# A change to a kernel

A Trainium2 kernel in raw Bass. Each change is traced through the code before it is run; then its result is given, and at the end why.

## The inputs

From the reference program:

~~~python
kernel_name = 'mk_macaron_d1_jaxref_r8_24705e'
_drawn_inputs = setup_inputs
def setup_inputs(seed: int=0):
    np.random.seed(seed)
    _w = jnp.asarray
    def _L0_attn_setup():
        import jax, jax.numpy as jnp
        import numpy as np
        D_MODEL = 128
        D_INNER = 256
        D_STATE = 16
        DT_RANK = 64
        D_CONV = 4
        EPS = 1e-05
        B_SZ, L = (2, 256)
        def _silu(x):
            return x * jax.nn.sigmoid(x)
        key = jax.random.key(seed)
        ks = jax.random.split(key, 8)
        s = 0.02
        inp = {'x': jax.random.normal(ks[0], (B_SZ, L, D_MODEL), jnp.float32), 'in_proj_w': jax.random.normal(ks[1], (D_MODEL, 2 * D_INNER), jnp.float32) * s, 'conv_w': jax.random.normal(ks[2], (D_INNER, 1, D_CONV), jnp.float32) * s, 'conv_b': jnp.zeros((D_INNER,), jnp.float32), 'x_proj_w': jax.random.normal(ks[3], (D_INNER, DT_RANK + 2 * D_STATE), jnp.float32) * s, 'dt_proj_w': jax.random.normal(ks[4], (DT_RANK, D_INNER), jnp.float32) * s, 'dt_proj_b': jax.random.normal(ks[5], (D_INNER,), jnp.float32) * s, 'A_log': jnp.log(jnp.broadcast_to(jnp.arange(1, D_STATE + 1, dtype=jnp.float32), (D_INNER, D_STATE))), 'D': jnp.ones((D_INNER,), jnp.float32), 'out_proj_w': jax.random.normal(ks[6], (D_INNER, D_MODEL), jnp.float32) * s, 'norm_w': jnp.ones((D_MODEL,), jnp.float32)}
        return inp
    _L0_attn_in = _L0_attn_setup()
    def _L0_ffn_setup():
        import jax, jax.numpy as jnp
        import numpy as np
        TOP_K = 2
        key = jax.random.key(seed)
        k0, k1, k2, k3 = jax.random.split(key, 4)
        B, T, C, E, F = (4, 256, 128, 8, 512)
        x = jax.random.normal(k0, (B, T, C), dtype=jnp.float32)
        gate_w = jax.random.normal(k1, (C, E), dtype=jnp.float32) * 0.02
        w1 = jax.random.normal(k2, (E, C, F), dtype=jnp.float32) * 0.02
        w2 = jax.random.normal(k3, (E, F, C), dtype=jnp.float32) * 0.02
        return {'x': x, 'gate_w': gate_w, 'w1': w1, 'w2': w2}
    _L0_ffn_in = _L0_ffn_setup()
    _d = {'L0_attn_x': _L0_attn_in['x'], 'L0_attn_in_proj_w': _L0_attn_in['in_proj_w'], 'L0_attn_conv_w': _L0_attn_in['conv_w'], 'L0_attn_conv_b': _L0_attn_in['conv_b'], 'L0_attn_x_proj_w': _L0_attn_in['x_proj_w'], 'L0_attn_dt_proj_w': _L0_attn_in['dt_proj_w'], 'L0_attn_dt_proj_b': _L0_attn_in['dt_proj_b'], 'L0_attn_A_log': _L0_attn_in['A_log'], 'L0_attn_D': _L0_attn_in['D'], 'L0_attn_out_proj_w': _L0_attn_in['out_proj_w'], 'L0_attn_norm_w': _L0_attn_in['norm_w'], 'L0_ffn_gate_w': _L0_ffn_in['gate_w'], 'L0_ffn_w1': _L0_ffn_in['w1'], 'L0_ffn_w2': _L0_ffn_in['w2']}
    _x0 = _d['L0_attn_x']
    _d['L0_attn_x'] = jax.random.normal(jax.random.fold_in(jax.random.key(seed), 1), (16, 256, 128), dtype=_x0.dtype)
    del _x0
    return _d
def setup_inputs(seed=0):
    import zlib
    import numpy as np
    out = dict(_drawn_inputs(seed))
    spreads = {'L0_attn_conv_b': (0.0, 0.8), 'L0_attn_D': (1.0, 0.6), 'L0_attn_norm_w': (1.0, 0.6)}
    factors = {'L0_attn_in_proj_w': 8.0,
     'L0_attn_conv_w': 8.0,
     'L0_attn_x_proj_w': 8.0,
     'L0_attn_dt_proj_w': 8.0,
     'L0_attn_dt_proj_b': 8.0,
     'L0_attn_A_log': 8.0,
     'L0_attn_out_proj_w': 8.0}
    for name, (base, spread) in spreads.items():
        noise = np.random.default_rng([zlib.crc32(name.encode()), seed]).standard_normal(out[name].shape)
        drawn = base * np.exp(spread * noise) if base else spread * noise
        out[name] = jnp.asarray(drawn.astype(out[name].dtype))
    for name, factor in factors.items():
        out[name] = (out[name] * factor).astype(out[name].dtype)
    return out
~~~

## The kernel

This version passes the check below. Parts that the changes do not touch are left out, as marked.

~~~python
import concourse.bass as bass
from concourse import mybir
from contextlib import ExitStack
F32 = mybir.dt.float32
F32R = mybir.dt.float32r
BF16 = mybir.dt.bfloat16
I32 = mybir.dt.int32
U32 = mybir.dt.uint32
ALU = mybir.AluOpType
ACT = mybir.ActivationFunctionType
P = 128
BATCH, SEQ, C = 16, 256, 128
E, F = 8, 512
DI, NST, RANK, TAPS = 256, 16, 64, 4
W_CHUNK = 2
EPS = 1e-5
RSQRT_GUESS = float(0x5F3759DF)
TILES = BATCH * SEQ // P
PAIR_TILES = 4
PAIRS = TILES // PAIR_TILES
SEQ_TILES = SEQ // P
TOK = PAIR_TILES * P
KF = F // P
HALVES = DI // P
XP = RANK + 2 * NST
BC = 2 * NST
UNITS = NST // 2
UNIT = 2 * HALVES * SEQ
FIRST_FULL, END_FULL, LAST = 2, PAIRS - 1, PAIRS + 1
SEQ_START = (1, 15)
TRANSPOSE, CONV, GATE, XPROJ, DTPROJ = range(5)
UNIT0 = 6
SCAN_LAG, SUM_LAG = 1, 3
YFIN = UNIT0 + UNITS + SUM_LAG
OUTP = YFIN + 1
SEQ_END = OUTP + 1
FRONT_PLACES = (TRANSPOSE, CONV, GATE, XPROJ, DTPROJ, *range(UNIT0, UNIT0 + UNITS), OUTP)
class Stages:
    def __init__(self, j, ffn1, ssm, ffn2, next_route):
        self.j, self.ffn1, self.ssm, self.ffn2 = j, ffn1, ssm, ffn2
        order = sorted([(e, 0, e) for e in range(E) if ffn1] + [(e + 1.5, 1, e) for e in range(E) if ffn2])
        self.steps = [(s, e) for _, s, e in order]
        lead = 0 if ffn1 else 2
        self.l1 = {2 * (i + lead): i for i in range(len(self.steps))}
        self.l2 = {slot + 3: i for slot, i in self.l1.items()}
        self.combine = {slot + 4: i for slot, i in self.l1.items()}
        self.routes = [(0, 2, 1, -2)] if ffn2 else []
        self.seq_norm = None
        if ffn1:
            last = [slot for slot, i in self.l1.items() if self.steps[i][0] == 0][-1]
            self.seq_norm = last + 5
            if next_route:
                self.routes.append((last + 2, last + 3, 0, 1))
        ends = [max(self.combine) + 1] + ([SEQ_START[1] + SEQ_END + 1] if ssm else [])
        self.slots = max(ends + [r[1] + 3 for r in self.routes] + [self.seq_norm + 1 if ffn1 else 0])
        full = not isinstance(j, int)
        self.ffn_before = 16 * j - 16 if full or j > 0 and j < LAST and j != 1 else {0: 0, 1: 8, LAST: 16 * PAIRS - 8}[j]
        self.routes_before = 2 * j - 1 if full or 0 < j < PAIRS and j != 1 else {0: 1, 1: 2, PAIRS: 14, LAST: 15}[j]
        self.seqs_before = 2 * j - 2 if full or j else 0
        self.front_before = 2 * self.routes_before + len(FRONT_PLACES) * self.seqs_before
        order = []
        for slot in range(self.slots):
            for r, (_, at, _, _) in enumerate(self.routes):
                if slot == at:
                    order.append(("rows", r))
                if slot == at + 1:
                    order.append(("logits", r))
            order += [(at, q) for q, at in self.seq_tasks(slot) if at in FRONT_PLACES]
        self.front_at = {use: n for n, use in enumerate(order)}
    def seq_tasks(self, slot):
        if not self.ssm:
            return []
        return [(q, slot - SEQ_START[q]) for q in range(2) if 0 <= slot - SEQ_START[q] <= SEQ_END]
    def front(self, *use):
        return self.front_before + self.front_at[use]
    def pair(self, stage):
        return self.j - (2 if stage else 0)
def some(count):
    return not isinstance(count, int) or count > 0
def macaron_mamba_moe(nc, x, in_proj_w, conv_w, conv_b, x_proj_w, dt_proj_w, dt_proj_b, A_log, D,
                      out_proj_w, norm_w, gate_w, w1, w2, out):
    ctx = ExitStack()
    with ctx:
        def sb(name, shape, dt=F32):
            return ctx.enter_context(nc.sbuf_tensor(name, shape, dt))
        def ps(name, shape):
            return ctx.enter_context(nc.psum_tensor(name, shape, F32))
        def sem(name):
            return ctx.enter_context(nc.semaphore(name))
# ... lines 90 to 103 left out
        d_sb = sb("d_sb", [P, HALVES])
        alog_sb = sb("alog_sb", [P, HALVES, NST])
        a_sb = sb("a_sb", [P, HALVES, NST])
        xproj_sb = sb("xproj_sb", [P, HALVES, XP])
        xbc_sb = sb("xbc_sb", [P, HALVES, 3, BC])
        dtproj_sb = sb("dtproj_sb", [RANK, DI])
        outproj_sb = sb("outproj_sb", [P, HALVES, C])
        ident = sb("ident", [P, P])
        pick = sb("pick", [3 * BC, BC, P], BF16)
        expert_ids = sb("expert_ids", [P, E])
# ... lines 114 to 128 left out
        logits = sb("logits", [P, PAIR_TILES, E])
# ... lines 130 to 153 left out
        NDA = 4
        dA = sb("dA", [P, NDA, 2, HALVES, SEQ])
        w1_sb = dA[:, :, :, :, :].rearrange("p u n h t -> p (u n h t)").rearrange("p (e f) -> p e f", e=E)
        NDBU = 3
        dBu = sb("dBu", [P, NDBU, 2, HALVES, SEQ])
        state = sb("state", [P, 2, 2, HALVES, SEQ])
        cs = sb("cs", [P, 2, 2, SEQ])
        prod = sb("prod", [P, 2, 2, HALVES, SEQ])
        yskip = sb("yskip", [P, HALVES, SEQ])
        yT = sb("yT", [P, HALVES, SEQ])
        hP = ps("hP", [P, 2, 2, TOK])
        oP = ps("oP", [P, PAIR_TILES, C])
        front = ps("front", [P, TOK])
        bP = ps("bP", [P, 2, SEQ])
        yP = ps("yP", [P, HALVES, SEQ])
        x0_in = sem("x0_in")
        x_in = sem("x_in")
# ... lines 171 to 173 left out
        w1_split = sem("w1_split")
        small_in = sem("small_in")
        ident_ready = sem("ident_ready")
        ident_zero = sem("ident_zero")
        a_exp_ready = sem("a_exp_ready")
        a_ready = sem("a_ready")
        ssm_weights_ready = sem("ssm_weights_ready")
        route_rows_ready = sem("route_rows_ready")
        seq_rows_ready = sem("seq_rows_ready")
        lnT_ready = sem("lnT_ready")
        front_full = sem("front_full")
        front_read = sem("front_read")
# ... lines 186 to 194 left out
        dA_ready = sem("dA_ready")
        bc3_ready = sem("bc3_ready")
        b_full = sem("b_full")
        b_read = sem("b_read")
        scan_done = sem("scan_done")
        prod_ready = sem("prod_ready")
        prod_done = sem("prod_done")
        sum_done = sem("sum_done")
        y_ready = sem("y_ready")
        out_done = sem("out_done")
        block = ctx.enter_context(nc.Block())
        SMALL_DMAS = 11
        def iterations(eng, body):
            body(Stages(0, True, False, False, True))
            body(Stages(1, True, True, False, True))
            with eng.Fori(FIRST_FULL, END_FULL) as j:
                body(Stages(j, True, True, True, True))
            body(Stages(PAIRS - 1, True, True, True, False))
            body(Stages(PAIRS, False, True, True, False))
            body(Stages(LAST, False, False, True, False))
        @block.sync
        def _(sp):
            sp.dma_start(x_all[:, 0:PAIR_TILES, :], x_rows[:, 0:PAIR_TILES, :]).then_inc(x0_in, 16)
            sp.dma_start(gate_sb[:, :], gate_w).then_inc(gate_in, 16)
            for c in range(E // W_CHUNK):
                es = slice(c * W_CHUNK, (c + 1) * W_CHUNK)
                sp.dma_start(w1_sb[:, es, :], w1[es].rearrange("e c f -> c e f")).then_inc(w1_in[c], 16)
                sp.dma_start(w2_sb[:, es, :, :], w2[es].rearrange("e (k p) c -> p e k c", p=P)).then_inc(w2_in[c], 16)
            sp.dma_start(x_all[:, PAIR_TILES:, :], x_rows[:, PAIR_TILES:, :]).then_inc(x_in, 16)
            def body(st):
                if st.ffn2:
                    sp.wait_ge(combined, st.ffn_before + len(st.steps))
                    t = st.pair(1) * PAIR_TILES
                    sp.dma_start(out_rows[:, bass.ds(t, PAIR_TILES), :],
                                 x_all[:, bass.ds(t, PAIR_TILES), :]).then_inc(out_done, 16)
            iterations(sp, body)
            sp.wait_ge(out_done, 16 * PAIRS)
        @block.gpsimd
        def _(pool):
            pool.memset(ident[:, :], 0.0).then_inc(ident_zero, 1)
            pool.wait_ge(ident_zero, 1)
            pool.affine_select(out=ident[:, :], in_=ident[:, :], compare_op=ALU.not_equal, fill=1.0,
                               base=0, pattern=[[-1, P]], channel_multiplier=1).then_inc(ident_ready, 1)
            pool.iota(expert_ids[:, :], [[1, E]], base=0, channel_multiplier=0,
                      allow_small_or_imprecise_dtypes=True).then_inc(ident_ready, 1)
            def body(st):
                for slot in range(st.slots):
                    for q, at in st.seq_tasks(slot):
                        if UNIT0 <= at - SCAN_LAG < UNIT0 + UNITS:
                            k = at - SCAN_LAG - UNIT0
                            u = (st.seqs_before + q) * UNITS + k
                            pool.wait_ge(scan_done, u + 1)
                            pool.wait_ge(front_read, st.front(UNIT0 + k, q) + 1)
                            if some(u - 1):
                                pool.wait_ge(sum_done, u - 1)
                            pool.tensor_tensor(prod[:, k % 2], state[:, k % 2],
                                               cs[:, k % 2].unsqueeze(2).broadcast_to([P, 2, HALVES, SEQ]),
                                               ALU.mult).then_inc(prod_ready, 1)
                            pool.wait_ge(prod_ready, u + 1)
                            pool.tensor_tensor(prod[:, k % 2, 0], prod[:, k % 2, 0], prod[:, k % 2, 1],
                                               ALU.add).then_inc(prod_done, 1)
            iterations(pool, body)
        @block.scalar
        def _(act):
            act.dma_start(inproj_sb[:, :], in_proj_w).then_inc(small_in, 16)
            act.dma_start(taps_sb[:, :, :], conv_w.rearrange("d o k -> (o d) k").partition_broadcast(P)).then_inc(small_in, 16)
            act.dma_start(normw_sb[:, :], norm_w.rearrange("(p o) -> p o", o=1)).then_inc(small_in, 16)
            with nc.allow_non_contiguous_dma(reason="vectors of 256 over partitions"):
                act.dma_start(convb_sb[:, :], conv_b.rearrange("(h p) -> p h", p=P)).then_inc(small_in, 16)
                act.dma_start(dtb_sb[:, :], dt_proj_b.rearrange("(h p) -> p h", p=P)).then_inc(small_in, 16)
                act.dma_start(d_sb[:, :], D.rearrange("(h p) -> p h", p=P)).then_inc(small_in, 16)
            act.dma_start(alog_sb[:, :, :], A_log.rearrange("(h p) n -> p h n", p=P)).then_inc(small_in, 16)
            act.dma_start(xproj_sb[:, :, :], x_proj_w.rearrange("(h p) n -> p h n", p=P)).then_inc(small_in, 16)
            act.dma_start(dtproj_sb[:, :], dt_proj_w).then_inc(small_in, 16)
            act.dma_start(outproj_sb[:, :, :], out_proj_w.rearrange("(h p) n -> p h n", p=P)).then_inc(small_in, 16)
            act.dma_start(xbc_sb[:, :, 0, :], x_proj_w[:, RANK:XP].rearrange("(h p) n -> p h n", p=P)).then_inc(small_in, 16)
            act.wait_ge(small_in, 16 * SMALL_DMAS)
            act.preload_act_table_set("natural_log_exp_and_others")
            act.activation(a_sb[:, :, :], alog_sb[:, :, :], ACT.Exp).then_inc(a_exp_ready, 1)
            def router_exp(r):
                act.preload_act_table_set("natural_log_exp_and_others")
                act.wait_ge(gap_ready, r + 1)
                act.activation(top_exp[:, :], top_gap[:, :], ACT.Exp).then_inc(gap_exp_ready, 1)
            def body(st):
                if isinstance(st.j, int) and st.j == 1:
                    act.wait_ge(a_ready, 1)
                for slot in range(st.slots):
                    if slot in st.l1:
                        i = st.l1[slot]
                        f = st.ffn_before + i
                        act.preload_act_table_set("gelu_and_others")
                        if some(f - 1):
                            act.wait_ge(o_full, f - 1)
                        for g in range(2):
                            act.wait_ge(h_full, 2 * f + g + 1)
                            act.activation(hT[:, i % 2, 2 * g:2 * g + 2, :], hP[:, g], ACT.Gelu).then_inc(gelu_done, 1)
                    for r, (_, at, _, _) in enumerate(st.routes):
                        if slot == at + 2:
                            router_exp(st.routes_before + r)
                    for q, at in st.seq_tasks(slot):
                        m = st.seqs_before + q
                        if at == CONV:
                            act.preload_act_table_set("silu_and_others")
                            act.wait_ge(front_full, st.front(at, q) + 1)
                            if some(m - 1):
                                act.wait_ge(y_ready, m - 1)
                            for h in range(HALVES):
                                ins = act.activation(xi[:, q, h, :], front[:, h * SEQ:(h + 1) * SEQ], ACT.Silu,
                                                     bias=convb_sb[:, h:h + 1])
                            ins.then_inc(front_read, 1)
                        if at == GATE:
                            act.preload_act_table_set("silu_and_others")
                            act.wait_ge(front_full, st.front(at, q) + 1)
                            act.activation(sres[:, q, :, :], front[:, :].rearrange("p (h t) -> p h t", h=HALVES),
                                           ACT.Silu).then_inc(front_read, 1)
                        if at == DTPROJ + 1:
                            act.preload_act_table_set("natural_log_exp_and_others")
                            act.wait_ge(sp_arg, 2 * m + 1)
                            act.activation(ez[:, :, :], zneg[:, :, :], ACT.Exp).then_inc(sp_act, 1)
                            act.wait_ge(sp_arg, 2 * m + 2)
                            act.activation(lnz[:, :, :], ez1[:, :, :], ACT.Ln).then_inc(sp_act, 1)
                        if UNIT0 <= at < UNIT0 + UNITS:
                            k = at - UNIT0
                            if k % 2 == 0:
                                act.preload_act_table_set("natural_log_exp_and_others")
                                if k == 0:
                                    act.wait_ge(delta_ready, m + 1)
                                for kk in (k, k + 1):
                                    u = m * UNITS + kk
                                    if some(u - NDA + 1):
                                        act.wait_ge(scan_done, u - NDA + 1)
                                    for n in range(2):
                                        for h in range(HALVES):
                                            ins = act.activation(dA[:, kk % NDA, n, h, 1:SEQ], delta[:, h, 1:SEQ], ACT.Exp,
                                                                 scale=a_sb[:, h, 2 * kk + n:2 * kk + n + 1])
                                    ins.then_inc(dA_ready, 1)
                            u = m * UNITS + k
                            act.wait_ge(front_full, st.front(at, q) + 1)
                            if some(u - 1):
                                act.wait_ge(prod_done, u - 1)
                            act.activation(cs[:, k % 2], front[:, :].rearrange("p (n t) -> p n t", n=2),
                                           ACT.Copy).then_inc(front_read, 1)
            router_exp(0)
            iterations(act, body)
        @block.vector
        def _(dve):
            def rsqrt(dst, src, eps):
                n = slice(0, src.shape[1])
                dve.tensor_scalar(rs_in[:, n], src, eps, None, ALU.add)
                dve.drain()
                dve.tensor_scalar(rs_int[:, n], rs_in[:, n].bitcast(I32), 1, None, ALU.logical_shift_right)
                dve.tensor_scalar(rs_half[:, n], rs_in[:, n], -0.5, None, ALU.mult)
                dve.drain()
                dve.tensor_scalar(dst.bitcast(I32), rs_int[:, n], -1.0, RSQRT_GUESS, ALU.mult, ALU.add)
                dve.drain()
                for _ in range(3):
# ... lines 351 to 353 left out
                    dve.drain()
                    dve.scalar_tensor_tensor(dst, rs_t[:, n], 1.5, dst, ALU.add, ALU.mult)
                    dve.drain()
            def mean_and_var(t0, n):
                dve.drain()
                for i in range(n):
                    dve.bn_stats(stats[:, i, :], x_all[:, bass.ds(t0 + i, 1), :].squeeze(1))
                dve.drain()
                for i in range(n):
                    dve.bn_aggr(moments[:, i, :], stats[:, i, :])
                dve.drain()
            def normalise(t0):
                mean_and_var(t0, PAIR_TILES)
                rsqrt(rstd[:, :], moments[:, :, 1], EPS)
                for i in range(PAIR_TILES):
                    ins = dve.tensor_scalar(route_rows[:, i, :], x_all[:, bass.ds(t0 + i, 1), :].squeeze(1),
                                            moments[:, i, 0:1], rstd[:, i:i + 1], ALU.subtract, ALU.mult)
                ins.then_inc(route_rows_ready, 1)
            def normalise_seqs(t0):
                xs = x_all[:, bass.ds(t0, PAIR_TILES), :]
                mean_and_var(t0, PAIR_TILES)
                rsqrt(rstd[:, :], moments[:, :, 1], EPS)
                dve.tensor_tensor(rms_in[:, :], rstd[:, :], rstd[:, :], ALU.mult)
                for i in range(PAIR_TILES):
                    dve.tensor_scalar(lrow[:, i, :], x_all[:, bass.ds(t0 + i, 1), :].squeeze(1),
                                      moments[:, i, 0:1], rstd[:, i:i + 1], ALU.subtract, ALU.mult)
                dve.drain()
                dve.tensor_tensor(rms_in[:, :], rms_in[:, :], moments[:, :, 1], ALU.mult)
                dve.tensor_tensor(xs, xs, lrow[:, :, :], ALU.add)
                dve.drain()
                rsqrt(rstd2[:, :], rms_in[:, :], EPS)
                for i in range(PAIR_TILES):
                    ins = dve.tensor_scalar(seq_rows[:, i, :], lrow[:, i, :], rstd2[:, i:i + 1], None, ALU.mult)
                ins.then_inc(seq_rows_ready, 1)
            def take_rows(s, use):
                dve.wait_ge(front_full, use + 1)
                dve.tensor_copy(lnT_hi[s][:, :], front[:, :])
                dve.tensor_copy(lnT[:, :], front[:, :]).then_inc(front_read, 1)
                dve.drain()
                dve.tensor_tensor(lnT_lo[s][:, :], lnT[:, :], lnT_hi[s][:, :].bitcast(F32), ALU.subtract).then_inc(lnT_ready, 1)
            def route(s, r, use):
                dve.wait_ge(front_full, use + 1)
                dve.tensor_copy(logits[:, :, :].rearrange("p t e -> p (t e)"),
                                front[:, 0:PAIR_TILES * E]).then_inc(front_read, 1)
                dve.drain()
                for i in range(PAIR_TILES):
                    dve.max(top[:, i, :], logits[:, i, :])
                dve.drain()
                dve.tensor_tensor(top_gap[:, :], top[:, :, 1], top[:, :, 0], ALU.subtract).then_inc(gap_ready, 1)
                for i in range(PAIR_TILES):
                    dve.max_index(top_at[:, i, :], top[:, i, :], logits[:, i, :])
                dve.drain()
                dve.tensor_copy(top_atf[:, :, :], top_at[:, :, 0:2])
                dve.wait_ge(gap_exp_ready, r + 1)
                dve.tensor_scalar(top_sum[:, :], top_exp[:, :], 1.0, None, ALU.add)
                dve.drain()
                dve.reciprocal(top_sum[:, :], top_sum[:, :])
                dve.drain()
                dve.tensor_scalar(top_w[:, :, 0], top_sum[:, :], 0.5, None, ALU.mult)
                dve.scalar_tensor_tensor(top_w[:, :, 1], top_exp[:, :], 0.5, top_sum[:, :], ALU.mult, ALU.mult)
                full = [P, PAIR_TILES, E]
                for k in range(2):
                    dve.tensor_tensor(onehot[:, k], expert_ids[:, :].unsqueeze(1).broadcast_to(full),
                                      top_atf[:, :, k:k + 1].broadcast_to(full), ALU.is_equal)
                dve.drain()
                for k in range(2):
                    dve.tensor_tensor(onehot[:, k], onehot[:, k], top_w[:, :, k:k + 1].broadcast_to(full), ALU.mult)
                dve.drain()
                dve.tensor_tensor(combine_w[s][:, :, :], onehot[:, 0], onehot[:, 1], ALU.add)
                dve.drain()
            def split_w1(c):
                es = slice(c * W_CHUNK, (c + 1) * W_CHUNK)
                dve.wait_ge(w1_in[c], 16)
                dve.tensor_copy(w1_hi[:, es, :], w1_sb[:, es, :])
                dve.drain()
                dve.tensor_tensor(w1_lo[:, es, :], w1_sb[:, es, :], w1_hi[:, es, :].bitcast(F32),
                                  ALU.subtract).then_inc(w1_split, 1)
# ... lines 431 to 434 left out
            dve.wait_ge(ident_ready, 2)
            route(0, 0, 1)
            for c in range(1, E // W_CHUNK):
                split_w1(c)
            dve.drain()
            def ssm_weights():
                dve.wait_ge(small_in, 16 * SMALL_DMAS)
                dve.tensor_scalar(inproj_sb[:, :], inproj_sb[:, :], normw_sb[:, 0:1], None, ALU.mult)
                dve.memset(xnT[:, 0:TAPS - 1], 0.0)
                dve.memset(dA[:, :, :, :, 0:1], 0.0)
                dve.drain()
                for k in range(TAPS):
                    dve.tensor_tensor(convw_sb[:, k, :], inproj_sb[:, 0:DI], taps_sb[:, :, k], ALU.mult)
                dve.tensor_copy(resw_sb[:, :], inproj_sb[:, DI:])
                for part in (1, 2):
                    dve.tensor_copy(xbc_sb[:, :, part, :], xbc_sb[:, :, 0, :])
                dve.wait_ge(ident_ready, 2)
                for part in range(3):
                    r = slice(part * BC, (part + 1) * BC)
                    dve.tensor_copy(pick[r], ident[r, r].unsqueeze(2).broadcast_to([BC, BC, P]))
                dve.drain()
                dve.wait_ge(a_exp_ready, 1)
                dve.tensor_scalar(a_sb[:, :, :], a_sb[:, :, :], -1.0, None, ALU.mult).then_inc(a_ready, 1)
            def body(st):
                if isinstance(st.j, int) and st.j == 0:
                    dve.wait_ge(x_in, 16)
                for slot in range(st.slots):
                    if slot in st.combine:
                        i = st.combine[slot]
                        s, e = st.steps[i]
                        t0 = st.pair(s) * PAIR_TILES
# ... lines 466 to 468 left out
                        for t in range(PAIR_TILES):
                            xt = x_all[:, bass.ds(t0 + t, 1), :].squeeze(1)
                            ins = dve.scalar_tensor_tensor(xt, oP[:, t, :], combine_w[s][:, t, e:e + 1], xt,
                                                           ALU.mult, ALU.add)
                        ins.then_inc(combined, 1)
                    for r, (norm, at, s, ahead) in enumerate(st.routes):
                        if slot == norm:
                            normalise((st.j + ahead) * PAIR_TILES)
                        if slot == at + 1:
                            take_rows(s, st.front("rows", r))
                        if slot == at + 2:
                            route(s, st.routes_before + r, st.front("logits", r))
                    if slot == st.seq_norm:
                        normalise_seqs(st.j * PAIR_TILES)
                    for q, at in st.seq_tasks(slot):
                        m = st.seqs_before + q
                        t0 = (st.j - 1) * PAIR_TILES + q * SEQ_TILES
                        xs = x_all[:, bass.ds(t0, SEQ_TILES), :]
# ... lines 487 to 504 left out
                        if at == DTPROJ + 1:
                            dve.wait_ge(front_full, st.front(DTPROJ, q) + 1)
                            for h in range(HALVES):
                                ins = dve.tensor_scalar(z[:, h, :], front[:, h * SEQ:(h + 1) * SEQ],
                                                        dtb_sb[:, h:h + 1], None, ALU.add)
                            ins.then_inc(front_read, 1)
                            dve.drain()
                            dve.scalar_tensor_tensor(zneg[:, :, :], z[:, :, :], -1.0, z[:, :, :], ALU.mult,
                                                     ALU.min).then_inc(sp_arg, 1)
                            dve.wait_ge(sp_act, 2 * m + 1)
                            dve.tensor_scalar(ez1[:, :, :], ez[:, :, :], 1.0, None, ALU.add).then_inc(sp_arg, 1)
                            dve.drain()
                            dve.scalar_tensor_tensor(ez[:, :, :], ez1[:, :, :], -1.0, ez[:, :, :], ALU.add, ALU.subtract)
                            dve.drain()
                            dve.wait_ge(sp_act, 2 * m + 2)
                            dve.tensor_tensor(lnz[:, :, :], lnz[:, :, :], ez[:, :, :], ALU.subtract)
                            dve.drain()
                            if some(m):
                                dve.wait_ge(dA_ready, m * UNITS)
                            dve.scalar_tensor_tensor(delta[:, :, :], z[:, :, :], 0.0, lnz[:, :, :], ALU.max,
                                                     ALU.add).then_inc(delta_ready, 1)
                            dve.drain()
                            dve.tensor_tensor(udx[:, :, :], delta[:, :, :], xi[:, q, :, :], ALU.mult)
                            dve.drain()
                        if UNIT0 <= at < UNIT0 + UNITS:
                            k = at - UNIT0
                            shape = [P, 2, HALVES, SEQ]
                            u = m * UNITS + k
                            dve.wait_ge(b_full, u + 1)
                            if some(u - NDBU + 1):
# ... lines 535 to 537 left out
                        if UNIT0 <= at - SCAN_LAG < UNIT0 + UNITS:
                            k = at - SCAN_LAG - UNIT0
                            u = m * UNITS + k
                            dve.wait_ge(b_read, u + 1)
                            dve.wait_ge(dA_ready, u + 1)
                            if some(u - 1):
                                dve.wait_ge(prod_done, u - 1)
                            dve.tensor_tensor_scan(state[:, k % 2].rearrange("p n h t -> p (n h t)"),
                                                   dA[:, k % NDA].rearrange("p n h t -> p (n h t)"),
                                                   dBu[:, k % NDBU].rearrange("p n h t -> p (n h t)"),
                                                   0.0, ALU.mult, ALU.add).then_inc(scan_done, 1)
                        if at == YFIN:
                            dve.wait_ge(sum_done, (m + 1) * UNITS)
                            for h in range(HALVES):
                                dve.scalar_tensor_tensor(yskip[:, h, :], xi[:, q, h, :], d_sb[:, h:h + 1], yP[:, h, :],
                                                         ALU.mult, ALU.add)
                            dve.drain()
                            dve.tensor_tensor(yT[:, :, :], yskip[:, :, :], sres[:, q], ALU.mult).then_inc(y_ready, 1)
                        if at == OUTP + 1:
                            dve.wait_ge(front_full, st.front(OUTP, q) + 1)
                            dve.tensor_tensor(xs, xs, front[:, 0:SEQ_TILES * C].rearrange("p (t c) -> p t c", c=C),
                                              ALU.add).then_inc(front_read, 1)
                            dve.drain()
            ssm_weights()
            dve.sem_inc(ssm_weights_ready, 1)
            iterations(dve, body)
        @block.tensor
        def _(pe):
            pe.wait_ge(ident_ready, 2)
            def transpose_rows(r, use):
                pe.wait_ge(route_rows_ready, r + 1)
                if some(use):
                    pe.wait_ge(front_read, use)
                for t in range(PAIR_TILES):
                    ins = pe.transpose(front[:, t * P:(t + 1) * P], route_rows[:, t, :], ident[:, :])
                ins.then_inc(front_full, 1)
            def router_logits(r, use):
                pe.wait_ge(front_read, use)
                pe.wait_ge(lnT_ready, r + 1)
                for t in range(PAIR_TILES):
                    ins = pe.matmul(front[:, t * E:(t + 1) * E], lnT[:, t * P:(t + 1) * P], gate_sb[:, :],
                                    start=True, stop=True)
                ins.then_inc(front_full, 1)
            transpose_rows(0, 0)
            pe.wait_ge(gate_in, 16)
            router_logits(0, 1)
            def body(st):
                if isinstance(st.j, int) and st.j == 1:
                    pe.wait_ge(ssm_weights_ready, 1)
                for slot in range(st.slots):
                    if slot in st.l1:
                        i = st.l1[slot]
                        s, e = st.steps[i]
                        f = st.ffn_before + i
                        first_use = isinstance(st.j, int) and st.j == 0
                        if first_use and e % W_CHUNK == 0:
                            pe.wait_ge(w1_split, e // W_CHUNK + 1)
                        for g in range(2):
                            if some(2 * f + g - 1):
                                pe.wait_ge(gelu_done, 2 * f + g - 1)
                            for k in range(2):
                                c0 = (2 * g + k) * P
                                pe.matmul(hP[:, g, k, :], w1_hi[:, e, c0:c0 + P], lnT_hi[s][:, :], start=True, stop=False)
                                pe.matmul(hP[:, g, k, :], w1_hi[:, e, c0:c0 + P], lnT_lo[s][:, :], start=False, stop=False)
                                ins = pe.matmul(hP[:, g, k, :], w1_lo[:, e, c0:c0 + P], lnT_hi[s][:, :], start=False, stop=True)
                            ins.then_inc(h_full, 1)
                    if slot in st.l2:
                        i = st.l2[slot]
                        s, e = st.steps[i]
                        f = st.ffn_before + i
                        if isinstance(st.j, int) and st.j == 0 and e % W_CHUNK == 0:
                            pe.wait_ge(w2_in[e // W_CHUNK], 16)
                        pe.wait_ge(gelu_done, 2 * f + 2)
# ... lines 611 to 614 left out
                                ins = pe.matmul(oP[:, t, :], hT[:, i % 2, k, t * P:(t + 1) * P], w2_sb[:, e, k, :],
                                                start=k == 0, stop=k == KF - 1)
                        ins.then_inc(o_full, 1)
                    for r, (_, at, _, _) in enumerate(st.routes):
                        if slot == at:
                            transpose_rows(st.routes_before + r, st.front("rows", r))
                        if slot == at + 1:
                            router_logits(st.routes_before + r, st.front("logits", r))
                    for q, at in st.seq_tasks(slot):
                        m = st.seqs_before + q
                        if at in FRONT_PLACES:
                            before = st.front(at, q)
                            if at >= UNIT0 and at < UNIT0 + UNITS:
                                u = m * UNITS + at - UNIT0
                                if at == UNIT0:
                                    pe.wait_ge(bc3_ready, m + 1)
# ... lines 631 to 638 left out
                            if at == TRANSPOSE:
                                pe.wait_ge(seq_rows_ready, st.j)
                                for t in range(SEQ_TILES):
                                    ins = pe.transpose(front[:, t * P:(t + 1) * P], seq_rows[:, q * SEQ_TILES + t, :], ident[:, :])
                            elif at == CONV:
                                for h in range(HALVES):
# ... lines 645 to 663 left out
                            elif at == OUTP:
                                pe.wait_ge(y_ready, m + 1)
                                for t in range(SEQ_TILES):
                                    for h in range(HALVES):
                                        ins = pe.matmul(front[:, t * C:(t + 1) * C], yT[:, h, t * P:(t + 1) * P],
                                                        outproj_sb[:, h, :], start=h == 0, stop=h == HALVES - 1)
                            else:
                                for n in range(2):
                                    ins = pe.matmul(front[:, n * SEQ:(n + 1) * SEQ], pick[:, NST + 2 * (at - UNIT0) + n, :],
                                                    bc3[:, :], start=True, stop=True)
                            ins.then_inc(front_full, 1)
                        k = at - UNIT0 - SUM_LAG
                        if 0 <= k < UNITS:
                            u = m * UNITS + k
                            if k == 0 and some(m):
                                pe.wait_ge(y_ready, m)
                            pe.wait_ge(prod_done, u + 1)
                            ins = pe.matmul(yP[:, :, :].rearrange("p h t -> p (h t)"), ident[:, :],
                                            prod[:, k % 2, 0].rearrange("p h t -> p (h t)"),
                                            start=k == 0, stop=k == UNITS - 1)
                            ins.then_inc(sum_done, 1)
            iterations(pe, body)
_INS = ["L0_attn_x", "L0_attn_in_proj_w", "L0_attn_conv_w", "L0_attn_conv_b", "L0_attn_x_proj_w",
        "L0_attn_dt_proj_w", "L0_attn_dt_proj_b", "L0_attn_A_log", "L0_attn_D", "L0_attn_out_proj_w",
        "L0_attn_norm_w", "L0_ffn_gate_w", "L0_ffn_w1", "L0_ffn_w2"]
def kernel(**inputs):
    import numpy as _np
    import concourse.bacc as _bacc
# ... lines 692 to 695 left out
    for name in _INS:
        a = _np.ascontiguousarray(inputs[name])
        arrays[f"in_{name}"] = a
        args.append(nc.dram_tensor(f"in_{name}", a.shape, _mybir.dt.from_np(a.dtype), kind="ExternalInput").ap())
    out = nc.dram_tensor("out", (BATCH, SEQ, C), F32, kind="ExternalOutput").ap()
    macaron_mamba_moe(nc, *args, out)
    r = _run(nc, [arrays], core_ids=[0])
    return r.results[0]["out"]
~~~

## The check

Each version is built for the chip and then run in the instruction-level simulator with its race detector on. The run must end, and the outputs must be finite and agree with the reference within bounds. A version can fail by a data race, a semaphore race, a deadlock, NaN or inf, wrong values, a read of memory that it has not written, or a refusal by the build. The simulator fills memory that was never written with NaN and refuses most reads of bytes that still belong to an earlier tile.

## Change 1, to the kernel above

~~~diff
--- before.py
+++ after.py
@@ -28,6 +28,7 @@
 UNIT = 2 * HALVES * SEQ
 FIRST_FULL, END_FULL, LAST = 2, PAIRS - 1, PAIRS + 1
 SEQ_START = (1, 15)
+SEQ_START_ONE_FFN = (1, 11)
 TRANSPOSE, CONV, GATE, XPROJ, DTPROJ = range(5)
 UNIT0 = 6
 SCAN_LAG, SUM_LAG = 1, 3
@@ -38,6 +39,8 @@
 class Stages:
     def __init__(self, j, ffn1, ssm, ffn2, next_route):
         self.j, self.ffn1, self.ssm, self.ffn2 = j, ffn1, ssm, ffn2
+        self.seq_start = SEQ_START if ffn1 and ffn2 else SEQ_START_ONE_FFN
+        self.pool_adds = ffn1 and ffn2
         order = sorted([(e, 0, e) for e in range(E) if ffn1] + [(e + 1.5, 1, e) for e in range(E) if ffn2])
         self.steps = [(s, e) for _, s, e in order]
         lead = 0 if ffn1 else 2
@@ -48,29 +51,27 @@
         self.seq_norm = None
         if ffn1:
             last = [slot for slot, i in self.l1.items() if self.steps[i][0] == 0][-1]
-            self.seq_norm = last + 5
+            self.seq_norm = last + 7
             if next_route:
                 self.routes.append((last + 2, last + 3, 0, 1))
-        ends = [max(self.combine) + 1] + ([SEQ_START[1] + SEQ_END + 1] if ssm else [])
-        self.slots = max(ends + [r[1] + 3 for r in self.routes] + [self.seq_norm + 1 if ffn1 else 0])
+        ends = [max(self.combine) + 1] + ([self.seq_start[1] + SEQ_END + 1] if ssm else [])
+        self.slots = max(ends + [r[1] + 4 for r in self.routes] + [self.seq_norm + 1 if ffn1 else 0])
         full = not isinstance(j, int)
         self.ffn_before = 16 * j - 16 if full or j > 0 and j < LAST and j != 1 else {0: 0, 1: 8, LAST: 16 * PAIRS - 8}[j]
         self.routes_before = 2 * j - 1 if full or 0 < j < PAIRS and j != 1 else {0: 1, 1: 2, PAIRS: 14, LAST: 15}[j]
         self.seqs_before = 2 * j - 2 if full or j else 0
+        self.added_before = 2 * UNITS * (j - 2)
         self.front_before = 2 * self.routes_before + len(FRONT_PLACES) * self.seqs_before
         order = []
         for slot in range(self.slots):
-            for r, (_, at, _, _) in enumerate(self.routes):
-                if slot == at:
-                    order.append(("rows", r))
-                if slot == at + 1:
-                    order.append(("logits", r))
+            order += [("rows", r) for r, route in enumerate(self.routes) if slot == route[1]]
             order += [(at, q) for q, at in self.seq_tasks(slot) if at in FRONT_PLACES]
+            order += [("logits", r) for r, route in enumerate(self.routes) if slot == route[1] + 2]
         self.front_at = {use: n for n, use in enumerate(order)}
     def seq_tasks(self, slot):
         if not self.ssm:
             return []
-        return [(q, slot - SEQ_START[q]) for q in range(2) if 0 <= slot - SEQ_START[q] <= SEQ_END]
+        return [(q, slot - self.seq_start[q]) for q in range(2) if 0 <= slot - self.seq_start[q] <= SEQ_END]
     def front(self, *use):
         return self.front_before + self.front_at[use]
     def pair(self, stage):
@@ -198,7 +199,7 @@
         b_read = sem("b_read")
         scan_done = sem("scan_done")
         prod_ready = sem("prod_ready")
-        prod_done = sem("prod_done")
+        prod_added = sem("prod_added")
         sum_done = sem("sum_done")
         y_ready = sem("y_ready")
         out_done = sem("out_done")
@@ -250,9 +251,10 @@
                             pool.tensor_tensor(prod[:, k % 2], state[:, k % 2],
                                                cs[:, k % 2].unsqueeze(2).broadcast_to([P, 2, HALVES, SEQ]),
                                                ALU.mult).then_inc(prod_ready, 1)
-                            pool.wait_ge(prod_ready, u + 1)
-                            pool.tensor_tensor(prod[:, k % 2, 0], prod[:, k % 2, 0], prod[:, k % 2, 1],
-                                               ALU.add).then_inc(prod_done, 1)
+                            if st.pool_adds:
+                                pool.wait_ge(prod_ready, u + 1)
+                                pool.tensor_tensor(prod[:, k % 2, 0], prod[:, k % 2, 0], prod[:, k % 2, 1],
+                                                   ALU.add).then_inc(prod_added, 1)
             iterations(pool, body)
         @block.scalar
         def _(act):
@@ -268,33 +270,36 @@
             act.dma_start(dtproj_sb[:, :], dt_proj_w).then_inc(small_in, 16)
             act.dma_start(outproj_sb[:, :, :], out_proj_w.rearrange("(h p) n -> p h n", p=P)).then_inc(small_in, 16)
             act.dma_start(xbc_sb[:, :, 0, :], x_proj_w[:, RANK:XP].rearrange("(h p) n -> p h n", p=P)).then_inc(small_in, 16)
-            act.wait_ge(small_in, 16 * SMALL_DMAS)
-            act.preload_act_table_set("natural_log_exp_and_others")
-            act.activation(a_sb[:, :, :], alog_sb[:, :, :], ACT.Exp).then_inc(a_exp_ready, 1)
+            loaded = [None]
+            def tables(name):
+                if loaded[0] != name:
+                    act.preload_act_table_set(name)
+                loaded[0] = name
             def router_exp(r):
-                act.preload_act_table_set("natural_log_exp_and_others")
+                tables("natural_log_exp_and_others")
                 act.wait_ge(gap_ready, r + 1)
                 act.activation(top_exp[:, :], top_gap[:, :], ACT.Exp).then_inc(gap_exp_ready, 1)
+            router_exp(0)
+            act.wait_ge(small_in, 16 * SMALL_DMAS)
+            act.activation(a_sb[:, :, :], alog_sb[:, :, :], ACT.Exp).then_inc(a_exp_ready, 1)
             def body(st):
+                loaded[0] = None
                 if isinstance(st.j, int) and st.j == 1:
                     act.wait_ge(a_ready, 1)
                 for slot in range(st.slots):
                     if slot in st.l1:
                         i = st.l1[slot]
                         f = st.ffn_before + i
-                        act.preload_act_table_set("gelu_and_others")
+                        tables("gelu_and_others")
                         if some(f - 1):
                             act.wait_ge(o_full, f - 1)
                         for g in range(2):
                             act.wait_ge(h_full, 2 * f + g + 1)
                             act.activation(hT[:, i % 2, 2 * g:2 * g + 2, :], hP[:, g], ACT.Gelu).then_inc(gelu_done, 1)
-                    for r, (_, at, _, _) in enumerate(st.routes):
-                        if slot == at + 2:
-                            router_exp(st.routes_before + r)
                     for q, at in st.seq_tasks(slot):
                         m = st.seqs_before + q
                         if at == CONV:
-                            act.preload_act_table_set("silu_and_others")
+                            tables("silu_and_others")
                             act.wait_ge(front_full, st.front(at, q) + 1)
                             if some(m - 1):
                                 act.wait_ge(y_ready, m - 1)
@@ -303,12 +308,12 @@
                                                      bias=convb_sb[:, h:h + 1])
                             ins.then_inc(front_read, 1)
                         if at == GATE:
-                            act.preload_act_table_set("silu_and_others")
+                            tables("silu_and_others")
                             act.wait_ge(front_full, st.front(at, q) + 1)
                             act.activation(sres[:, q, :, :], front[:, :].rearrange("p (h t) -> p h t", h=HALVES),
                                            ACT.Silu).then_inc(front_read, 1)
                         if at == DTPROJ + 1:
-                            act.preload_act_table_set("natural_log_exp_and_others")
+                            tables("natural_log_exp_and_others")
                             act.wait_ge(sp_arg, 2 * m + 1)
                             act.activation(ez[:, :, :], zneg[:, :, :], ACT.Exp).then_inc(sp_act, 1)
                             act.wait_ge(sp_arg, 2 * m + 2)
@@ -316,7 +321,7 @@
                         if UNIT0 <= at < UNIT0 + UNITS:
                             k = at - UNIT0
                             if k % 2 == 0:
-                                act.preload_act_table_set("natural_log_exp_and_others")
+                                tables("natural_log_exp_and_others")
                                 if k == 0:
                                     act.wait_ge(delta_ready, m + 1)
                                 for kk in (k, k + 1):
@@ -331,10 +336,12 @@
                             u = m * UNITS + k
                             act.wait_ge(front_full, st.front(at, q) + 1)
                             if some(u - 1):
-                                act.wait_ge(prod_done, u - 1)
+                                act.wait_ge(prod_ready, u - 1)
                             act.activation(cs[:, k % 2], front[:, :].rearrange("p (n t) -> p n t", n=2),
                                            ACT.Copy).then_inc(front_read, 1)
-            router_exp(0)
+                    for r, (_, at, _, _) in enumerate(st.routes):
+                        if slot == at + 3:
+                            router_exp(st.routes_before + r)
             iterations(act, body)
         @block.vector
         def _(dve):
@@ -476,8 +483,6 @@
                             normalise((st.j + ahead) * PAIR_TILES)
                         if slot == at + 1:
                             take_rows(s, st.front("rows", r))
-                        if slot == at + 2:
-                            route(s, st.routes_before + r, st.front("logits", r))
                     if slot == st.seq_norm:
                         normalise_seqs(st.j * PAIR_TILES)
                     for q, at in st.seq_tasks(slot):
@@ -541,7 +546,7 @@
                             dve.wait_ge(b_read, u + 1)
                             dve.wait_ge(dA_ready, u + 1)
                             if some(u - 1):
-                                dve.wait_ge(prod_done, u - 1)
+                                dve.wait_ge(prod_ready, u - 1)
                             dve.tensor_tensor_scan(state[:, k % 2].rearrange("p n h t -> p (n h t)"),
                                                    dA[:, k % NDA].rearrange("p n h t -> p (n h t)"),
                                                    dBu[:, k % NDBU].rearrange("p n h t -> p (n h t)"),
@@ -558,6 +563,9 @@
                             dve.tensor_tensor(xs, xs, front[:, 0:SEQ_TILES * C].rearrange("p (t c) -> p t c", c=C),
                                               ALU.add).then_inc(front_read, 1)
                             dve.drain()
+                    for r, (_, at, s, _) in enumerate(st.routes):
+                        if slot == at + 3:
+                            route(s, st.routes_before + r, st.front("logits", r))
             ssm_weights()
             dve.sem_inc(ssm_weights_ready, 1)
             iterations(dve, body)
@@ -618,8 +626,6 @@
                     for r, (_, at, _, _) in enumerate(st.routes):
                         if slot == at:
                             transpose_rows(st.routes_before + r, st.front("rows", r))
-                        if slot == at + 1:
-                            router_logits(st.routes_before + r, st.front("logits", r))
                     for q, at in st.seq_tasks(slot):
                         m = st.seqs_before + q
                         if at in FRONT_PLACES:
@@ -677,11 +683,19 @@
                             u = m * UNITS + k
                             if k == 0 and some(m):
                                 pe.wait_ge(y_ready, m)
-                            pe.wait_ge(prod_done, u + 1)
-                            ins = pe.matmul(yP[:, :, :].rearrange("p h t -> p (h t)"), ident[:, :],
-                                            prod[:, k % 2, 0].rearrange("p h t -> p (h t)"),
-                                            start=k == 0, stop=k == UNITS - 1)
+                            if st.pool_adds:
+                                pe.wait_ge(prod_added, st.added_before + q * UNITS + k + 1)
+                            else:
+                                pe.wait_ge(prod_ready, u + 1)
+                            states = 1 if st.pool_adds else 2
+                            for n in range(states):
+                                ins = pe.matmul(yP[:, :, :].rearrange("p h t -> p (h t)"), ident[:, :],
+                                                prod[:, k % 2, n].rearrange("p h t -> p (h t)"),
+                                                start=k == 0 and n == 0, stop=k == UNITS - 1 and n == states - 1)
                             ins.then_inc(sum_done, 1)
+                    for r, (_, at, _, _) in enumerate(st.routes):
+                        if slot == at + 2:
+                            router_logits(st.routes_before + r, st.front("logits", r))
             iterations(pe, body)
 _INS = ["L0_attn_x", "L0_attn_in_proj_w", "L0_attn_conv_w", "L0_attn_conv_b", "L0_attn_x_proj_w",
         "L0_attn_dt_proj_w", "L0_attn_dt_proj_b", "L0_attn_A_log", "L0_attn_D", "L0_attn_out_proj_w",
~~~

### Trace

1. Hunks in order.
 - `SEQ_START_ONE_FFN = (1, 11)`: second sequence starts earlier in stages with one FFN.
 - `Stages`: `seq_start`, `pool_adds`, `seq_norm` at `last + 7`, slots `r[1] + 4`, `added_before`; the front order puts "logits" at `route[1] + 2`, after the slot's sequence tasks.
 - Semaphore `prod_done` becomes `prod_added`.
 - Pool: the add on `prod` runs only if `pool_adds`.
 - ACT: `tables` caches the table set; `router_exp(0)` moves before the `a_sb` Exp; router exps go to slot `at + 3`, at the end; the `cs` wait becomes `prod_ready`.
 - DVE: `route` moves to the end of slot `at + 3`; the scan wait becomes `prod_ready`.
 - PE: `router_logits` moves to the end of slot `at + 2`; the sum takes one or two matmuls into `yP`.

2. Numbers: UNITS=8, YFIN=17, OUTP=18, SEQ_END=19, PAIRS=8. Start 11 applies to j=1 and j=8. There q0 has units in slots 7..14, YFIN in 18, OUTP in 19. q1 has TRANSPOSE in 11, XPROJ in 14, units in 17..24, YFIN in 28.

3. Pool and sum. Does a `prod_ready` wait still protect `cs` and `state`? Both are read only by the multiply that increments `prod_ready`. A wait for u-1 means units 0..u-2 have multiplied, and the slot k%2 was last used by u-2. The multiply itself waits `sum_done` u-1, so `prod[k%2]` has been summed. Closed.

4. `prod_added` counts. j=2, q=0, k=0 waits for 16*(2-2)+0+0+1 = 1. j=2, q=1, k=7 waits for 16. j=3 starts at 17, and j=7 ends at 96, which is 6 stages of 16. Stages 1 and 8 never increment it and PE waits `prod_ready` u+1 there. The two matmuls start on k=0, n=0 and stop on k=7, n=1. `yP` is 512 fp32, one bank, and PE clears it only after `y_ready` m. Closed.

5. Does the earlier q1 deadlock over `front` in j=1? Slot 17: PE does the rows transpose, then unit 0 of q1. The unit's front use needs `take_rows` on DVE in slot 18, while DVE in slot 17 waits `b_full`. The PE branch prints `if at >= UNIT0 ...` straight after `before = ...`, so the general wait on `before` cannot precede that block; the bP matmuls themselves are among lines 631 to 638, left out. If they stand in that block, `b_full` rises before PE blocks, and DVE reaches slot 18.

6. Slot 19 of j=1: q0 OUTP, q1 unit 2, then logits. Unit 2 needs DVE's OUTP+1 read in slot 20, which comes before DVE's own unit 3 wait. Logits then need ACT's copy of unit 2. DVE's `route` at the end of slot 20 copies logits and raises `front_read`; that frees PE's unit 3 and so ACT's unit 3 copy, after which `router_exp` meets `gap_ready`. The PE, ACT and DVE orders agree with `front_at`. No cycle is seen in the printed lines.

7. `bc3` in a single buffer: q0's last unit and q1's XPROJ share slot 14, with q0 first. The Trainium skill states that matmuls complete in program order, so XPROJ's `front_full` follows q0's last `bc3` read. The write of `bc3` is in left-out lines; nothing further is claimed.

8. ACT tables: `loaded[0] = None` at each body start, so the loop's back edge cannot leave a stale belief. The `a_sb` Exp uses the set that `router_exp(0)` loaded. `route(0, 0, 1)` on DVE runs before `ssm_weights`, so moving `router_exp(0)` earlier creates no cycle. Closed.

9. Waits that went with moved blocks. `router_logits` holds `pe.wait_ge(lnT_ready, r + 1)`, the only printed wait on `lnT_ready`. `take_rows` writes `lnT_hi[s]`, then `lnT`, which carries `front_read`, then drains, then writes `lnT_lo[s]`, which carries `lnT_ready`. The readers on PE are the first-layer matmuls: `lnT_hi[s]` and `lnT_lo[s]`. Which l1 comes first after a route for s=1?

10. Route `(0, 2, 1, -2)`: rows in slot 2, `take_rows` in slot 3, logits in slot 4 now, in slot 3 before. Full stage order: (0,0), (1,0), (1.5, stage 1, e=0), so s=1's first step is index 2, l1 slot 4. Stages without ffn1 have lead 2, so index 0 is also l1 slot 4. In slot 4 PE runs `if slot in st.l1` first and the logits at the very end. Formerly logits in slot 3 put the `lnT_ready` wait ahead of this l1; now that wait comes after it.

11. Does another wait order it? The l1 block is printed whole: `w1_split` (j=0 only), `gelu_done` 2f+g-1, then the matmuls. The gelu it waits for is the previous step's, whose ACT waits are `o_full` and `h_full`, both from PE.

12. Could the front chain close it in j=2? In slot 2, after rows, q0's CONV follows as the next front use, and its wait implies `take_rows`'s `front_read`. That covers `lnT_hi[1]`, whose copy is issued before the incrementing one. It does not cover `lnT_lo[1]`, written after that increment. GATE in slot 3 waits for ACT's CONV read, and ACT's CONV waits `front_full` and `y_ready` of an earlier sequence. The l2 of slot 3 is step 0, whose own combine is in slot 4; lines 611 to 614 are left out, but a wait there for the free oP bank concerns earlier combines. No printed edge leads from the `lnT_lo[1]` write to the slot 4 read.

13. Stage LAST removes even that chain: `Stages(LAST, False, False, True, False)` has no sequence tasks. PE transposes rows in slot 2, has no l2 before slot 7, and reaches l1 in slot 4 with only `gelu_done` waits, met by the previous stage's steps. It reads `lnT_hi[1]` and `lnT_lo[1]` while DVE has yet to copy the rows out of `front`. Those bytes still hold pair 6's rows, so values would be wrong too. All of l1 here is printed.

14. The s=0 route is unaffected: in a full stage rows are in slot 29, `take_rows` in 30, logits in 31, and the next s=0 l1 is in the following body's slot 0, after PE's `lnT_ready` wait. `combine_w[1]` is written in slot 5 and first read by the combine in slot 8; `combine_w[0]` is last read in slot 30 and written in 32. Only the `lnT` operands lost their order.

15. Weighing. The deadlock suspicions close as far as the printed lines go. The missing `lnT_ready` order exists on every schedule: first as `lnT_lo[1]` written by DVE and read by PE in stage j=2, and most plainly in LAST, where both operands are unordered. Stale values would be a consequence, but the race detector should meet the unordered pair first. The forecast is a data race on `lnT_lo[1]`.

Verdict before the run: it fails with a data race (chance of passing: 4 in 100).

### Result

The version failed with a data race.

~~~text
RaceCondition: Single-core race (core 0)
READ(lnT_lo1) without proper synchronization with prior op WRITE(lnT_lo1) which is DVE instruction #421, but this READ is only synchronized with DVE instructions through #420.
Prior Instruction I-2582 : DVE TensorTensor out=[dt.float32r@lnT_lo1_set:[[512, 128], [1, 512]]] in=[dt.float32@lnT_set:[[512, 128], [1, 512]], dt.float32@lnT_hi1_set:[[512, 128], [1, 512]]] op=AluOpType.subtract  update:S[lnT_ready]++1
Current Instruction I-5005 :  PE Matmult out=[dt.float32@hP_set:[[2048, 128], [1, 512]]] in=[dt.float32r@lnT_lo1_set:[[512, 128], [1, 512]], dt.float32r@w1_hi_set:[[4096, 128], [1, 128]]] start_tensor_calc=False stop_tensor_calc=False tile_size=(128, 128) tile_position=(0, 0) 
~~~

## Trying a fix

Steps 9, 10 and 12 found this fault. DVE #421 is the subtract of `take_rows` into `lnT_lo[1]`, raising `lnT_ready`; the PE matmul in slot 4 is covered only through #420. A repair must put the `lnT_ready` wait ahead of each stage's first `s == 1` layer-one matmul, leaving the delayed logits alone.

~~~diff
--- before.py
+++ after.py
@@ -599,4 +599,6 @@
                         f = st.ffn_before + i
                         first_use = isinstance(st.j, int) and st.j == 0
+                        if s == 1 and e == 0:
+                            pe.wait_ge(lnT_ready, st.routes_before + 1)
                         if first_use and e % W_CHUNK == 0:
                             pe.wait_ge(w1_split, e // W_CHUNK + 1)
~~~

The `s == 1` route is index 0 of its stage, so `routes_before + 1` is its count: 4 at j=2, 14 at j=7, 15 at PAIRS, 16 at LAST. The wait also covers both copies. `take_rows` in slot 3 needs only PE's rows from slot 2, so slot 4 should not deadlock; the next route raises the count only after these matmuls. The main risk is a second fault in the shifted `front` order or in left-out lines. Chance of passing: 88 in 100.

The patched version passed the check.

The run confirms that the missing wait was the fault the check met; the patched version was not run on a chip. The patch cures it and keeps the late logits, giving up only slot 4 matmuls issued ahead of the subtract. "needs only PE's rows from slot 2" holds for the printed wait in `take_rows`; DVE's earlier work, such as `normalise` in slot 0, also precedes it. The counts 4, 14, 15 and 16 also include the first route's `lnT_ready` increment: its `take_rows` call is not printed and is taken to stand in left-out lines 431 to 434. No other place is seen to mend.

## Why change 1 failed

By the code, `front_read` on the `lnT` copy does not cover the later subtract. Before the change, the `lnT_ready` wait of the logits in slot 3 protected the slot 4 matmuls. A chip could be harmed too: the Trainium skill's architecture page says engines run in parallel and synchronize only through semaphores, so PE may read an old or half-written `lnT_lo[1]` (not run).

The trace in hindsight. Steps 9 to 12 decide it and hold: the moved `lnT_ready` wait, the slot 4 read, and a `front_read` chain that stops before the subtract.

Step 12's chain rests on left-out PE waits. Step 5's deadlock answer rests on bP matmuls in left-out lines, and step 7 leaves the `bc3` write open. The patched version, which keeps those parts of the change, settles steps 5 and 7 for the check; for step 12 there is only the fit with the message.

Step 13's further exposure in `LAST`, where `lnT_hi[1]` is unordered as well, was not reached by the failing run. The patched version does not have it: the wait there is for 15 + 1 = 16, the count after the last route.

To carry over. When a helper that holds a semaphore wait is moved later on its queue, list every later instruction that relied on that wait, and check whether any now issues ahead of it. An increment on an earlier instruction of the producer does not cover a later write.
